# A change to a kernel

A Trainium2 kernel in raw Bass. Each change is traced through the code before it is run; then its result is given, and at the end why.

## The inputs

From the reference program:

~~~python
kernel_name = 'mk_decoder_preln_d1_seqx_r4_597c94'
~~~

The reference program's inputs, by name, type and shape:

~~~text
x: float32 [16, 256, 256]
ctx_1024: float32 [16, 256, 256]
mask_BxS2_bf0: bool [16, 256]
L0_attn_W_qk: float32 [256, 256]
L0_attn_W_v: float32 [256, 256]
L0_attn_alibi_slope: float32 [1]
L0_xattn_wq: float32 [256, 256]
L0_xattn_wk: float32 [256, 256]
L0_xattn_wv: float32 [256, 256]
L0_xattn_wfc: float32 [256, 256]
L0_ffn_w_gate: float32 [256, 8]
L0_ffn_w_gate_up: float32 [8, 256, 2048]
L0_ffn_w_down: float32 [8, 1024, 256]
~~~

## The kernel

This version passes the check below. Parts that the changes do not touch are left out, as marked.

~~~python
from contextlib import ExitStack
import numpy as np
import concourse.bass as bass
from concourse import mybir
F32 = mybir.dt.float32
F16 = mybir.dt.float16
U32 = mybir.dt.uint32
I32 = mybir.dt.int32
U8 = mybir.dt.uint8
ALU = mybir.AluOpType
ACT = mybir.ActivationFunctionType
AX = mybir.AxisListType
B, S, D = 16, 256, 256
P = 128
NT = S // P
NC = D // P
H, HD = 16, 16
HJ = H // 2
# ... lines 19 to 46 left out
WSCALE, RSCALE, ASCALE = 128.0, 32.0, 32.0
PSCALE, XSCALE = 128.0, 32.0
# ... lines 49 to 53 left out
def decoder_layer(nc, x, ctx_t_in, mask, mask_t_in, w_qk, w_v, slope, wq, wk, wv, wfc, w_gate, w_gu, w_down, out):
    with ExitStack() as stack:
        def sb(name, shape, dt=F32):
            return stack.enter_context(nc.sbuf_tensor(name, shape, dt))
        attention = ExitStack()
        def ab(name, shape, dt=F32):
            return attention.enter_context(nc.sbuf_tensor(name, shape, dt))
        def bank(name):
            return stack.enter_context(nc.psum_tensor(name, [P, 512], F32))
        def sem(name):
            return stack.enter_context(nc.semaphore(name))
        def sems(name, n=2):
            return [sem(f"{name}{i}") for i in range(n)]
# ... lines 67 to 82 left out
        wg_sb = sb("wg_sb", [P, NC, E])
        wg_split = sb("wg_split", [P, 2, NC, E], F16)
        WQK, WK, WV1, WQ, WV2, WFC = range(6)
        HI, LO = 0, 1
        x_res = sb("x_res", [P, B * NT, D])
# ... lines 88 to 93 left out
        sum1 = sb("sum1", [P, NT])
# ... lines 95 to 101 stand in the diff
        rstd3 = sb("rstd3", [P, NT])
# ... lines 103 to 198 left out
        q_lo = ab("q_lo", [P, NC, S], F16)
        k_hi = ab("k_hi", [P, NC, S], F16)
        k_lo = ab("k_lo", [P, NC, S], F16)
        w_split = ab("w_split", [P, 6, 2, NC, D], F16)
        Q_ROWS, MASK_ROW, MAX_ROW = 2 * HD, 6 * HD, 6 * HD + 1
        k_stack = ab("k_stack", [P, 2, 2, HJ, S], F16)
        q_stack = ab("q_stack", [P, 2, HJ, S], F16)
        v_aug = ab("v_aug", [P, 2, NT, H, 32])
# ... lines 207 to 215 stand in the diff
        wgu_sb, wd_sb = [], []
        for j in range(STREAMS):
            wgu_sb.append(sb(f"wgu_sb{j}", [P, 2, NC * 2 * F], F16))
            wd_sb.append(sb(f"wd_sb{j}", [P, 2, FC * D], F16))
        rows = sb("rows", [P, STREAMS, 2 * D], F16)
# ... lines 221 to 228 left out
        second = x_res[:].rearrange("p t d -> p (t d)").bitcast(F16)
# ... lines 230 to 237 left out
        s_ring = [bank(f"s_ring{i}") for i in range(2)]
        t_ring = [bank(f"t_ring{i}") for i in range(2)]
        pv = bank("pv")
        front = [bank(f"front{i}") for i in range(2)]
        tail = bank("tail")
# ... lines 243 to 247 left out
        def bank_v(n):
            return pv if isinstance(n, int) and n < 2 else front[0]
        down_banks = [s_ring[0], pv]
        consts_loaded, slope_loaded, gate_loaded = map(sem, "consts_loaded slope_loaded gate_loaded".split())
        raw_loaded = sems("raw_loaded", 6)
        pool_const = sem("pool_const")
        q_zeroed, mask_rows_set, alibi_set, alibi_masked = map(
            sem, "q_zeroed mask_rows_set alibi_set alibi_masked".split())
        w_hi = sem("w_hi")
        w_lo = sem("w_lo")
        mask_set = sem("mask_set")
        rows_set = sem("rows_set")
        x_loaded, ctx_loaded = sems("x_loaded"), sems("ctx_loaded")
        ln1_step, ln1_var, ln1_rstd, ln1_done = map(sem, "ln1_step ln1_var ln1_rstd ln1_done".split())
        ln2_step, ln2_var, ln2_rstd, ln2_done = map(sem, "ln2_step ln2_var ln2_rstd ln2_done".split())
        xnt_ps, xnt_sb, xnt_lo, q1_ps, q1_sb, v1_ps, v1_sb = map(
            sem, "xnt_ps xnt_sb xnt_lo q1_ps q1_sb v1_ps v1_sb".split())
        sc_ps, s1_step, nmax1_sb, p1_sb, rsum1_sb = map(sem, "sc_ps s1_step nmax1_sb p1_sb rsum1_sb".split())
        p1t_ps, p1t_sb, at_ps, x1_sb = map(sem, "p1t_ps p1t_sb at_ps x1_sb".split())
        xn2t_ps, xn2t_sb, xn2t_lo, ctxt_sb, ctxt_lo = map(sem, "xn2t_ps xn2t_sb xn2t_lo ctxt_sb ctxt_lo".split())
        q_ps, qhi_sb, qlo_sb, k_ps, khi_sb, klo_sb = map(sem, "q_ps qhi_sb qlo_sb k_ps khi_sb klo_sb".split())
        v2_ps, v2_sb = sem("v2_ps"), sem("v2_sb")
        k_stacked, q_stacked = sems("k_stacked"), sems("q_stacked")
        K_STACKS, Q_STACKS = 7, 4
# ... lines 272 to 278 stand in the diff
            sem, "xn3_hi xn3_lo xn3t_in gate_ps gate_step logits_sb gexp_sb".split())
        chosen_sb, rank_ps, place_step, rank_sb, entry_sb, pos_sb = map(
            sem, "chosen_sb rank_ps place_step rank_sb entry_sb pos_sb".split())
        scattered, entry_free, normed_out = sems("scattered"), sem("entry_free"), sems("normed_out")
        piece_in = sems("piece_in")
        piece_hi, piece_split, piece_out = map(sem, "piece_hi piece_split piece_out".split())
        slot_step, table_sb, fill_step = map(sem, "slot_step table_sb fill_step".split())
        entry_in, row_sb, place_sb, y_out = sems("entry_in", STREAMS), sem("row_sb"), sem("place_sb"), sem("y_out")
# ... lines 287 to 289 left out
        gu_ps, silu_sb, act_sb = map(sem, "gu_ps silu_sb act_sb".split())
        ahi_sb, alo_sb, down_ps, y0_sb, y1_sb, act_used = map(sem, "ahi_sb alo_sb down_ps y0_sb y1_sb act_used".split())
        zeroed, pads_out, stream_out, k_zeroed, ones_set = map(sem, "zeroed pads_out stream_out k_zeroed ones_set".split())
        act_passed, vec_passed, pool_passed, sp_passed = map(sem, "act_passed vec_passed pool_passed sp_passed".split())
# ... lines 294 to 309 left out
        def _(sp):
# ... lines 311 to 329 left out
            sp.dma_start(wg_sb[:], w_gate.rearrange("(c p) n -> p c n", p=P)).then_inc(gate_loaded, 16)
# ... lines 331 to 335 left out
            def store_normed(c, p):
                sp.wait_ge(xn3_lo, c + 2)
                sp.dma_start(normed[bass.ds(c * S, S)].rearrange("(t p) d -> p t d", p=P), xn3_h[:, p]
                             ).then_inc(normed_out[p], 16)
            def transpose_normed(c, p):
                sp.wait_ge(xn3_lo, c + 2)
                sp.sem_inc(sp_passed, 1)
                sp.wait_ge(gate_ps, c + 1)
# ... lines 344 to 349 stand in the diff
                for i in range(CHUNKS):
# ... lines 351 to 370 left out
            for p in range(2):
                sp.wait_ge(k_zeroed, p + 1)
                sp.dma_start(q_stack[MASK_ROW:MASK_ROW + 1, p], row_const[0:HJ, 0]).then_inc(rows_set, 16)
                for r in range(2):
                    sp.dma_start(k_stack[MAX_ROW + r:MAX_ROW + r + 1, p, r], row_const[0:HJ, 1]).then_inc(rows_set, 16)
            sp.wait_ge(mask_rows_set, 1)
            sp.dma_start(mask_rows, mask_h[:]).then_inc(rows_set, 16)
            for p in range(2):
                sp.sem_inc(normed_out[p], 16)
            sp.sem_inc(xn3t_in, 32)
            sp.wait_ge(zeroed, 1)
            sp.dma_start(normed[B * S:B * S + SLOT], xn3_h[:, 1, 0]).then_inc(pads_out, 16)
            sp.dma_start(out[B * S:B * S + SLOT], xn3_h[:, 1, 0].bitcast(F32)).then_inc(pads_out, 16)
# ... lines 384 to 411 left out
            def stack_max(s, p):
                sp.wait_ge(nmt_sb, s + 1)
# ... lines 414 to 422 left out
            def load_down(e, j, cond=None):
# ... lines 424 to 429 stand in the diff
                    load_next(b + 4, p)
# ... lines 431 to 493 left out
            def transpose_rows(j, g):
# ... lines 495 to 500 stand in the diff
            for j in range(STREAMS):
                entries_at(j, j)
            sp.wait_ge(piece_out, 16 * CHUNKS * B)
            first = expert(0)
            load_gate_up(first, 0)
# ... lines 506 to 508 left out
                entries_at(STREAMS + j, j)
# ... lines 510 to 515 stand in the diff
                if j == 2:
# ... lines 517 to 530 left out
            def slot(s, j, g, weights, ahead):
# ... lines 532 to 538 left out
                if ahead:
                    sp.wait_ge(row_sb, s + STREAMS + 1)
                    if isinstance(s, int) and s + 2 * STREAMS >= FULL:
# ... lines 542 to 547 stand in the diff
                    transpose_normed(B - 1, 1)
# ... lines 549 to 569 left out
        @block.gpsimd
# ... lines 571 to 576 stand in the diff
            def f_norm1(n, p):
# ... lines 578 to 580 left out
                pool.sem_inc(pool_passed, 1)
                for t in range(NT):
                    o = nc.gpsimd.tensor_scalar(xn[:, t], x_in[:, p, t], moments[:, 0, t, 0:1], rstd[:, 0, t:t + 1],
                                                ALU.subtract, ALU.mult)
# ... lines 585 to 635 left out
            def scatter_first(c, p, u):
                pool.wait_ge(scattered[1 - p], 64 * u + (FILL if p == 0 else 0))
                pool.sem_inc(entry_free, 1)
                pool.wait_ge(entry_sb, 2 * c + 2)
                pool.wait_ge(pos_sb, c + 1)
                pool.sem_inc(pool_passed, 1)
# ... lines 642 to 646 left out
            def rest(src, halves, ready, lo, n):
                pool.wait_ge(ready, n + 1)
                nc.gpsimd.tensor_tensor(halves[:, LO], src[:], halves[:, HI], ALU.subtract).then_inc(lo, 1)
            def xn_rest(n):
                rest(xn_t, xn_h, xnt_sb, xnt_lo, n)
            def ctx_rest(n):
                rest(ctx_t, ctx_h, ctxt_sb, ctxt_lo, n)
# ... lines 654 to 663 stand in the diff
                pool.sem_inc(pool_passed, 1)
                for c in range(0, CHUNK, LOCKED):
                    o = nc.gpsimd.tensor_tensor(w_halves[:, i, 1, c:c + LOCKED], w_scaled[:, i, c:c + LOCKED],
                                                w_halves[:, i, 0, c:c + LOCKED], ALU.subtract)
# ... lines 668 to 735 left out
            def gather(s, j, g):
# ... lines 737 to 740 left out
                pool.sem_inc(pool_passed, 1)
# ... lines 742 to 752 left out
            def scatter_results(s, j, g):
# ... lines 754 to 756 left out
                pool.sem_inc(pool_passed, 1)
# ... lines 758 to 790 left out
            for s in range(2 * STREAMS):
# ... lines 792 to 801 left out
                if s == 3:
                    xn3_rest(B - 1, 1)
                    pool.wait_ge(stream_out, 16 * B)
                    pool.wait_ge(pads_out, 32)
# ... lines 806 to 835 left out
        def _(act):
            def copy(to, frm):
                return nc.scalar.activation(to, frm, ACT.Copy)
            def as_chunks(bank_):
                return bank_[:].rearrange("p (c n) -> p c n", c=NC)
            act.wait_ge(ones_set, 1)
            for p in range(2):
                nc.scalar.activation(k_stack[:, p].rearrange("p r j q -> p (r j q)").bitcast(F32),
                                     ones[:, 0:1].to_broadcast([P, HJ * S]), ACT.Copy, scale=0.0).then_inc(k_zeroed, 1)
            def weight_hi(i):
                act.wait_ge(raw_loaded[i], 16)
                nc.scalar.activation(w_split[:, i, HI], w_raw[:, i], ACT.Copy, scale=PSCALE).then_inc(w_hi, 1)
            weight_hi(WQK)
            def f_xnt(n):
                act.wait_ge(xnt_ps, n + 1)
                nc.scalar.activation(xn_t[:], as_chunks(bank_a(n)), ACT.Copy, scale=XSCALE)
                nc.scalar.activation(xn_h[:, HI], as_chunks(bank_a(n)), ACT.Copy, scale=XSCALE).then_inc(xnt_sb, 1)
            def f_q1(n):
                act.wait_ge(q1_ps, n + 1)
                nc.scalar.activation(q1_t[:], as_chunks(bank_a(n)), ACT.Copy, scale=UNSCALE).then_inc(q1_sb, 1)
            def f_v1(n):
                act.wait_ge(v1_ps, n + 1)
                nc.scalar.activation(v1[:], as_chunks(bank_b(n)), ACT.Copy, scale=UNSCALE).then_inc(v1_sb, 1)
# ... lines 859 to 863 left out
            def f_probs_t(n):
                act.wait_ge(p1t_ps, n + 1)
                copy(p1_t[:], bank_a(n)[:, 0:3 * P].rearrange("p (b q) -> p b q", b=3)).then_inc(p1t_sb, 1)
            def f_xn2t(n):
                act.wait_ge(xn2t_ps, n + 1)
                nc.scalar.activation(xn2_t[:], as_chunks(bank_a(n)), ACT.Copy, scale=XSCALE)
                nc.scalar.activation(xn2_h[:, HI], as_chunks(bank_a(n)), ACT.Copy, scale=XSCALE).then_inc(xn2t_sb, 1)
            def f_ctxt(n, p, u):
# ... lines 872 to 875 left out
                nc.scalar.activation(ctx_h[:, HI], ctx_in[:, p], ACT.Copy, scale=XSCALE).then_inc(ctxt_sb, 1)
            def f_q(n, q, u):
# ... lines 878 to 880 left out
                nc.scalar.activation(q_hi[:], as_chunks(bank_b(n)), ACT.Copy, scale=HSCALE * UNSCALE).then_inc(qhi_sb, 1)
            def f_k(n, q, u):
# ... lines 883 to 885 left out
                nc.scalar.activation(k_hi[:], as_chunks(bank_b(n)), ACT.Copy, scale=UNSCALE).then_inc(khi_sb, 1)
            def f_v2(n, p):
# ... lines 888 to 894 stand in the diff
                nc.scalar.activation(nmax_t[:], s_ring[0][0:H, 0:S], ACT.Copy, scale=MAX_Q).then_inc(nmt_sb, 1)
            def h_exp(b, g, r):
# ... lines 897 to 899 left out
                elif r == 0 and g == 0:
                    act.wait_ge(mask_set, 1)
                act.sem_inc(act_passed, 1)
                nc.scalar.activation(probs_t[:, g % 2, r], t_ring[r][:].rearrange("p (j q) -> p j q", j=2),
                                     ACT.Exp, bias=mask_bias[:, g % 2, bass.ds(b, 1)]).then_inc(exp_sb, 1)
            def h_out(b, p, jp):
# ... lines 906 to 920 stand in the diff
            def split_hi(k, i, p, u):
                act.wait_ge(piece_in[p], 16 * CHUNKS * u)
                if isinstance(k, int) and k == 0:
                    act.wait_ge(w_lo, 2 * i + 2)
                elif i == 0:
                    act.wait_ge(piece_split, CHUNKS * k)
                    act.wait_ge(piece_out, 16 * CHUNKS * k)
                nc.scalar.activation(w_halves[:, i, 0], w_piece[:, p, i], ACT.Copy, scale=WSCALE)
                nc.scalar.activation(w_scaled[:, i], w_piece[:, p, i], ACT.Copy, scale=WSCALE).then_inc(piece_hi, 1)
# ... lines 930 to 985 left out
            def before_last():
# ... lines 987 to 1008 left out
# ... lines 1009 to 1014 stand in the diff
# ... lines 1015 to 1038 left out
                f_v2(1, 1)
# ... lines 1040 to 1048 stand in the diff
            def act_round(s, f):
# ... lines 1050 to 1055 left out
                copy(act_hi[:, f], act_t[:, f % 2]).then_inc(ahi_sb, 1)
# ... lines 1057 to 1070 left out
            def slot(s, j):
                first = isinstance(s, int) and s == 0
                for f in range(FP):
# ... lines 1074 to 1076 left out
                    nc.scalar.activation(silu_g[:, f % 2], gu_ring[f][:, 0:2 * SLOT], ACT.Silu,
                                         scale=1 / (WSCALE * RSCALE)).then_inc(silu_sb, 1)
# ... lines 1079 to 1086 left out
            act.wait_ge(nmt_sb, B)
# ... lines 1088 to 1111 left out
        def _(vec):
            def stats_of(src, st, step):
                vec.sem_inc(vec_passed, 1)
# ... lines 1115 to 1117 left out
            def aggregate(k, st, mo, step):
                vec.wait_ge(step, LN_STEPS * k + 1)
                vec.sem_inc(vec_passed, 1)
# ... lines 1121 to 1154 left out
            def f_sums(n):
                vec.wait_ge(p1_sb, n + 1)
                nc.vector.reciprocal(rsum1[:], sum1[:]).then_inc(rsum1_sb, 1)
# ... lines 1158 to 1174 left out
            def f_q(n):
                vec.wait_ge(qhi_sb, n + 1)
                nc.vector.scalar_tensor_tensor(q_lo[:], bank_b(n)[:].rearrange("p (c n) -> p c n", c=NC),
                                               HSCALE * UNSCALE, q_hi[:], ALU.mult, ALU.subtract).then_inc(qlo_sb, 1)
            def f_k(n):
                vec.wait_ge(khi_sb, n + 1)
                nc.vector.scalar_tensor_tensor(k_lo[:], bank_b(n)[:].rearrange("p (c n) -> p c n", c=NC), UNSCALE,
                                               k_hi[:], ALU.mult, ALU.subtract).then_inc(klo_sb, 1)
            def h_max(s, n0, n1):
                for n in range(n0, n1):
                    vec.wait_ge(s_ps, 16 * s + n + 1)
# ... lines 1186 to 1211 stand in the diff
                                               residual(c), ALU.mult, ALU.add).then_inc(x2_sb, 1)
# ... lines 1213 to 1217 left out
            def t_var3(c):
                vec.wait_ge(ln3_step, LN_STEPS * c + 2)
                nc.vector.tensor_scalar(var_eps3[:], moments3[:, :, 1], 1 / (RSCALE * RSCALE), EPS_LN / (RSCALE * RSCALE),
                                        ALU.mult, ALU.add).then_inc(ln3_var, 1)
# ... lines 1222 to 1226 left out
            def t_norm3(c):
                vec.wait_ge(xn3_lo, c + 1)
# ... lines 1229 to 1234 left out
            def t_shift(c):
                vec.wait_ge(gate_step, GATE_STEPS * c + 1)
                nc.vector.tensor_tensor(logits[:], gate_logits(), lmax[:].unsqueeze(2).to_broadcast([P, NT, E]),
                                        ALU.subtract).then_inc(logits_sb, 1)
# ... lines 1239 to 1244 left out
            def t_sum_recip(c):
                vec.wait_ge(gate_step, GATE_STEPS * c + 2)
                nc.vector.reciprocal(grec[:], gsum[:]).then_inc(gate_step, 1)
# ... lines 1248 to 1251 left out
            def t_top(c):
                vec.wait_ge(gate_step, GATE_STEPS * c + 4)
                vec.sem_inc(vec_passed, 1)
                for t in range(NT):
                    nc.vector.max(top_v[:, t], gprob[:, t]).then_inc(gate_step, 1)
            def t_top_index(c):
                vec.wait_ge(gate_step, GATE_STEPS * c + 6)
                vec.sem_inc(vec_passed, 1)
# ... lines 1260 to 1277 left out
            def t_den_recip(c):
                vec.wait_ge(gate_step, GATE_STEPS * c + 11)
                nc.vector.reciprocal(gdenr[:], gden1[:]).then_inc(gate_step, 1)
# ... lines 1281 to 1290 left out
            def t_rows(c, p):
                vec.wait_ge(entry_free, c + 1)
                vec.sem_inc(vec_passed, 1)
# ... lines 1294 to 1313 left out
            def t_next_row(c):
                vec.wait_ge(place_step, PLACE_STEPS * c + 1)
                nc.vector.tensor_tensor(next_row[:], next_row[:], tail[:, NT * E:(NT + 1) * E], ALU.add
                                        ).then_inc(rank_sb, 1)
# ... lines 1318 to 1330 left out
            def t_place(c, p):
# ... lines 1332 to 1334 left out
                t_pos(c)
# ... lines 1336 to 1345 stand in the diff
                if s:
# ... lines 1347 to 1425 left out
            nc.vector.memset(early_past[:], float(EARLY))
# ... lines 1427 to 1440 stand in the diff
                vec.wait_ge(w_hi, i + 1)
                nc.vector.scalar_tensor_tensor(w_split[:, i, LO], w_raw[:, i], PSCALE, w_split[:, i, HI],
                                               ALU.mult, ALU.subtract).then_inc(w_lo, 1)
            def query_zero():
                nc.vector.memset(q_stack[:], 0.0).then_inc(q_zeroed, 1)
            def masks():
                vec.wait_ge(consts_loaded, 16 * CONST_LOADS)
                nc.vector.tensor_scalar(mask_h[:], mask_u8[:], MASK_K, None, ALU.mult).then_inc(mask_rows_set, 1)
                nc.vector.tensor_scalar(mask_bias[:], mask_t8[:], MASK_BIAS, None, ALU.mult).then_inc(mask_set, 1)
            def alibi_scale():
                vec.wait_ge(slope_loaded, 16)
                vec.wait_ge(pool_const, 19)
                nc.vector.tensor_scalar(alibi[:], alibi[:], slope_sb[:, 0:1], None, ALU.mult).then_inc(alibi_set, 1)
            def fill_rows():
# ... lines 1455 to 1457 left out
                nc.vector.tensor_scalar(fill_i[:], fill_i[:], SLOT - 1, None, ALU.bitwise_and).then_inc(fill_step, 1)
# ... lines 1459 to 1464 stand in the diff
                weight_rest(0)
# ... lines 1466 to 1500 left out
                h_max(0, 7, 12)
# ... lines 1502 to 1510 stand in the diff
                step[0] += 1
                ins.then_inc(slot_step, 1)
                vec.wait_ge(slot_step, step[0])
            def count_rows(tokens):
                vec.wait_ge(rank_sb, tokens)
                then(nc.vector.tensor_tensor(count[:], next_row[0:1], region0[0:1], ALU.subtract))
# ... lines 1517 to 1622 left out
            def act_rest(s, f):
                vec.wait_ge(ahi_sb, FP * s + f + 1)
                nc.vector.tensor_tensor(act_lo[:, f], act_t[:, f % 2], act_hi[:, f], ALU.subtract).then_inc(alo_sb, 1)
            def slot_rows(s, j, g):
                vec.wait_ge(entry_in[j], 16 * g + (48 if isinstance(s, int) and s >= FULL else 16))
                vec.sem_inc(vec_passed, 1)
                nc.vector.tensor_copy(row_i[:, j:j + 1], slot_entry[:, bass.ds(s, 1), ROW]).then_inc(row_sb, 1)
            def slot_places(s, j):
                if not isinstance(s, int) or s >= STREAMS:
                    vec.wait_ge(y_out, 16 * (s - STREAMS + 1))
                vec.sem_inc(vec_passed, 1)
# ... lines 1634 to 1637 left out
            def result(s, j):
# ... lines 1639 to 1642 left out
                nc.vector.tensor_scalar(y_sb[:, j], down_banks[j % 2][:, 0:D], slot_gate[:, j:j + 1], None, ALU.mult
                                        ).then_inc(y1_sb, 1)
            def last_tail(s, f):
# ... lines 1646 to 1652 stand in the diff
                    t_norm3(B - 1)
# ... lines 1654 to 1663 left out
            def slot(s, j, g, more):
                first = isinstance(s, int) and s == 0
                for f in range(FP):
# ... lines 1667 to 1674 left out
                    if f == 2 and j % 2 == 0 and not first:
# ... lines 1676 to 1681 left out
                            slot_rows(s + STREAMS, j, g + 1)
# ... lines 1683 to 1689 stand in the diff
                h_max(b + 1, 0, 4)
# ... lines 1691 to 1697 left out
                h_max(b + 1, 12, 16)
# ... lines 1699 to 1705 stand in the diff
                t_logits(b - 1)
# ... lines 1707 to 1718 left out
        def _(pe):
            def transpose(to, frm):
                return nc.tensor.transpose(to, frm, ident[0:frm.shape[0], 0:frm.shape[0]])
            def transpose_tiles(bank_, src):
                for t in range(NT):
                    for c in range(NC):
                        o = transpose(bank_[:, c * S + t * P:c * S + (t + 1) * P], src[:, t, c * P:(c + 1) * P])
                return o
# ... lines 1727 to 1741 left out
            pe.sem_inc(gate_ps, 1)
            pe.wait_ge(pool_const, 19)
            def weights(n, w):
                if isinstance(n, int) and n == 0:
                    pe.wait_ge(w_lo, w + 1)
            def f_xnt(n):
                pe.wait_ge(ln1_done, n + 1)
                if not isinstance(n, int) or n > 1:
                    pe.wait_ge(v2_sb, n)
# ... lines 1751 to 1807 left out
            def f_v2(n):
                weights(n, WV2)
                weights(n, WFC)
                if isinstance(n, int) and n == 1:
                    pe.wait_ge(v2_sb, 1)
# ... lines 1813 to 1817 left out
            def h_scores(s, p, u, n0, n1):
                for n in range(n0, n1):
                    qt, j = n // HJ, n % HJ
                    later = not isinstance(s, int)
                    if n == 0:
                        pe.wait_ge(k_stacked[p], 16 * K_STACKS * (u + 1))
# ... lines 1824 to 1835 stand in the diff
                                             start=True, stop=True)
                    o.then_inc(s_ps, 1)
            def h_max(s):
                pe.wait_ge(smax, 16 * s + 16)
                for qt in range(NT):
                    o = transpose(s_ring[0][0:H, qt * P:(qt + 1) * P], nmax[:, qt].rearrange("p r j -> p (r j)"))
                o.then_inc(nmt_ps, 1)
            def h_scores_t(b, p, g, r):
                jp, kt = g // 2, g % 2
# ... lines 1845 to 1853 left out
            def h_values(b, p, g):
                jp, kt = g // 2, g % 2
                pe.wait_ge(exp_sb, 16 * b + 2 * g + 2)
                if g == 0:
                    pe.wait_ge(v2_sb, b + 1)
                if kt == 0 and (not isinstance(b, int) or b > 0 or jp >= 1):
                    pe.wait_ge(o_sb, 4 * b + jp)
                for r in range(2):
                    for jj in range(2):
                        q = 32 * (2 * r + jj)
                        o = nc.tensor.matmul(pv[q:q + 32, 0:S],
# ... lines 1865 to 1895 stand in the diff
                pe.wait_ge(xn3t_in, 16 * c + 48)
                products = [(r, w, k) for r, w in ((HI, HI), (LO, HI), (HI, LO)) for k in range(NC)]
                for t in range(NT):
                    for i, (r, w, k) in enumerate(products):
                        o = nc.tensor.matmul(tail[:, t * E:(t + 1) * E], xn3_t[:, t, NC * r + k], wg_split[:, w, k],
                                             start=(i == 0), stop=(i == len(products) - 1))
                o.then_inc(gate_ps, 1)
            def t_rank(c):
                pe.wait_ge(chosen_sb, c + 1)
                nc.tensor.matmul(tail[:, 0:NT * E], tri[:], chosen[:].rearrange("p t e -> p (t e)"),
                                 start=True, stop=False)
                nc.tensor.matmul(tail[:, E:2 * E], ones[:], chosen[:, 0], start=False, stop=True)
                nc.tensor.matmul(tail[:, NT * E:(NT + 1) * E], ones[:], chosen[:, 0], start=True, stop=False)
                nc.tensor.matmul(tail[:, NT * E:(NT + 1) * E], ones[:], chosen[:, 1], start=False, stop=True
# ... lines 1910 to 1921 stand in the diff
                    pe.wait_ge(max_stacked[p], 16 * h + 16)
                    h_scores_t(b, p, 0, 0)
# ... lines 1924 to 1931 stand in the diff
                    h_scores_t(b, p, 1, 0)
# ... lines 1933 to 1936 left out
                if c:
                    t_fc(b - 1)
# ... lines 1939 to 2020 left out
                if c:
# ... lines 2022 to 2033 stand in the diff
                h_scores(b + 1, q, h + p, 0, 2)
# ... lines 2035 to 2067 left out
                h_scores(b + 1, q, h + p, 14, 15)
# ... lines 2069 to 2074 stand in the diff
                f_k(0)
# ... lines 2076 to 2097 left out
                h_scores(0, 0, 0, 14, 16)
# ... lines 2099 to 2111 stand in the diff
                    pe.wait_ge(exp_sb, 16 * B - 3 + f)
                products = [(c, w, r) for c in range(NC) for w, r in ((HI, HI), (HI, LO), (LO, HI))]
# ... lines 2114 to 2132 left out
            def down(s, j, g, f):
                pe.wait_ge(alo_sb, FP * s + f + 1)
                if f == 0:
                    pe.wait_ge(wd_in[j], 16 * g + 16)
# ... lines 2137 to 2143 stand in the diff
                mixed = isinstance(s, int) and s >= FULL
# ... lines 2145 to 2155 left out
                for k in range(2):
                    for i, (a, w) in enumerate(products):
                        tile_ = 2 * f + k
                        o = nc.tensor.matmul(down_banks[j % 2][:, 0:D], a[:, f, k * SLOT:(k + 1) * SLOT],
                                             wd_sb[j][:, w, tile_ * D:(tile_ + 1) * D], start=(tile_ == 0 and i == 0),
                                             stop=(tile_ == FC - 1 and i == len(products) - 1))
                o.then_inc(down_ps if f == FP - 1 else act_used, 1)
# ... lines 2163 to 2172 stand in the diff
                if s == 4 and f == 1:
# ... lines 2174 to 2176 left out
            def slot(s, j, g):
# ... lines 2178 to 2180 left out
                for f in range(FP):
# ... lines 2182 to 2187 left out
                    elif not isinstance(s, int) or s > 0:
                        down(s - 1, (j - 1) % STREAMS, g - (0 if j else 1), FP - 2 + f)
# ... lines 2190 to 2197 stand in the diff
                    h_scores_t(b, 1, g, 0)
# ... lines 2199 to 2206 stand in the diff
                        t_fc_rest(b - 1)
# ... lines 2208 to 2226 left out
def kernel(x, ctx_1024, mask_BxS2_bf0, L0_attn_W_qk, L0_attn_W_v, L0_attn_alibi_slope, L0_xattn_wq, L0_xattn_wk,
           L0_xattn_wv, L0_xattn_wfc, L0_ffn_w_gate, L0_ffn_w_gate_up, L0_ffn_w_down):
    import concourse.bacc as bacc
# ... lines 2230 to 2238 stand in the diff
    aps = {k: nc.dram_tensor(f"in_{k}", v.shape, mybir.dt.from_np(v.dtype), kind="ExternalInput").ap()
           for k, v in given.items()}
    out = nc.dram_tensor("out", (B * S + SLOT, D), F32, kind="ExternalOutput").ap()
    decoder_layer(nc, **aps, out=out)
    r = run_bass_kernel_spmd(nc, [{f"in_{k}": v for k, v in given.items()}], core_ids=[0])
    return r.results[0]["out"][:B * S].reshape(B, S, D)
~~~

## The check

Each version is built for the chip and then run in the instruction-level simulator with its race detector on. The run must end, and the outputs must be finite and agree with the reference within bounds. A version can fail by a data race, a semaphore race, a deadlock, NaN or inf, wrong values, a read of memory that it has not written, or a refusal by the build. The simulator fills memory that was never written with NaN and refuses most reads of bytes that still belong to an earlier tile. The race detector takes semaphore waits and drains, with what follows from them, as order. Queue order serves between TensorE's matmuls and transposes, except in the row-tile case below; on another engine it does not order a compute instruction's write after an earlier compute instruction's read, whatever the distance. It also counts as data races, when nothing orders them, two engines on one PSUM bank and 32-partition quadrant, reads included; two matmuls from different row tiles of one tiling mode into one bank and quadrant; and two Pool instructions in which different Q7 cores both read or both write the same 16 partitions, the cores being counted from each operand's start partition. A wait on an engine's compute instruction covers its earlier compute instructions. Most reads of SBUF or PSUM bytes last written under another tensor's name are refused, padding included.

## Change 1, to the kernel above

~~~diff
--- before.py
+++ after.py
@@ -95,7 +95,6 @@
         rsum1 = sb("rsum1", [P, NT])
         nmax = sb("nmax", [P, NT, 2, HJ])
         nmax_t = sb("nmax_t", [H, S], F16)
-        rden = sb("rden", [P, NT, HJ // 2, 4])
         stats3 = sb("stats3", [P, NT, 6])
         moments3 = sb("moments3", [P, NT, 2])
         var_eps3 = sb("var_eps3", [P, NT])
@@ -207,9 +206,9 @@
         probs_t = ab("probs_t", [P, 2, 2, 2, S])
         o_nh = ab("o_nh", [P, 2, NC, S], F16)
         o_t = ab("o_t", [P, 2, HJ // 2, S])
-        o_n = ab("o_n", [P, NT, D])
-        o_nt = ab("o_nt", [P, NC, S])
-        xn3 = o_n
+        o_num = ab("o_num", [P, NC, S])
+        o_den = ab("o_den", [P, NC, S])
+        xn3 = o_den[:].rearrange("p c q -> p (c q)").rearrange("p (t d) -> p t d", t=NT)
         xn3_h = ab("xn3_h", [P, 2, NT, 2 * D], F16)
         xn3_t = ab("xn3_t", [P, NT, 2 * NC, P], F16)
         attention.close()
@@ -272,7 +271,7 @@
         s_ps, smax, nmt_ps, nmt_sb = map(sem, "s_ps smax nmt_ps nmt_sb".split())
         max_stacked = sems("max_stacked")
         st_ps, exp_sb, pv_ps, o_sb = map(sem, "st_ps exp_sb pv_ps o_sb".split())
-        oq_ps, on_step, on_sb, ont_ps, ont_sb, ont_lo = map(sem, "oq_ps on_step on_sb ont_ps ont_sb ont_lo".split())
+        on_in, on_step, on_sb, ont_sb, ont_lo = map(sem, "on_in on_step on_sb ont_sb ont_lo".split())
         fc_ps, x2_sb, ln3_step, ln3_var, ln3_rstd, ln3_done = map(
             sem, "fc_ps x2_sb ln3_step ln3_var ln3_rstd ln3_done".split())
         xn3_hi, xn3_lo, xn3t_in, gate_ps, gate_step, logits_sb, gexp_sb = map(
@@ -344,6 +343,17 @@
                 sp.sem_inc(sp_passed, 1)
                 sp.dma_start_transpose(xn3_t[:].rearrange("p t a n -> p (t a) n"),
                                        xn3_h[:, p].rearrange("p t d -> p (t d)")).then_inc(xn3t_in, 16)
+            def fetch_out(c, p):
+                sp.wait_ge(o_sb, 4 * c + 4)
+                sp.sem_inc(sp_passed, 1)
+                sp.wait_ge(ont_lo, c + 1)
+                sp.sem_inc(sp_passed, 1)
+                sp.dma_start(o_num[:].rearrange("p c q -> p (c q)"),
+                             o_t[0:P:2, p].rearrange("p j q -> p (j q)")).then_inc(on_in, 16)
+                sp.wait_ge(xn3_lo, c + 1)
+                sp.sem_inc(sp_passed, 1)
+                sp.dma_start(o_den[:].rearrange("p c q -> p (c q)"),
+                             o_t[1:P:2, p].rearrange("p j q -> p (j q)")).then_inc(on_in, 16)
             def load_pieces(b, k, p):
                 if not isinstance(b, int) or b >= 2:
                     sp.wait_ge(piece_hi, CHUNKS * (b - 1))
@@ -424,6 +434,8 @@
                 sp.dma_start(wd_sb[j][:], down_split[bass.ds(e, 1)].rearrange("e p a n -> p (e a) n"), cond=cond
                              ).then_inc(wd_in[j], 16)
             def iteration(b, p, h, c, t, s, f, n):
+                if c and f:
+                    fetch_out(b - 1, 1 - p)
                 if n:
                     load_pieces(b + 3, h + 1 + p, 1 - p)
                 if f and (not isinstance(b, int) or b + 4 < B):
@@ -495,6 +507,7 @@
                 sp.wait_ge(rows_in[j], 16 * g + 16)
                 sp.sem_inc(sp_passed, 1)
                 sp.dma_start_transpose(rows_t[:, j], rows[:, j]).then_inc(rows_t_in[j], 16)
+            fetch_out(B - 3, 1)
             sp.wait_ge(table_sb, 1)
             sp.wait_ge(scattered[1], 64 * (EARLY_TOKENS // 2) + 16)
             sp.wait_ge(scattered[0], 64 * (EARLY_TOKENS - EARLY_TOKENS // 2))
@@ -510,6 +523,7 @@
             sp.wait_ge(max_stacked[1], 16 * (B // 2))
             load_down(first, 0)
             sp.wait_ge(exp_sb, 16 * (B - 1))
+            fetch_out(B - 2, 0)
             transpose_rows(0, 0)
             transpose_rows(1, 0)
             for j in range(1, STREAMS):
@@ -542,6 +556,7 @@
                         half_entries_at(s + 2 * STREAMS, j)
                     else:
                         entries_at(s + 2 * STREAMS, j)
+            fetch_out(B - 1, 1)
             for s in range(2 * STREAMS):
                 if s == 2:
                     store_stream(B - 1)
@@ -571,6 +586,7 @@
         def _(pool):
             pool.sem_inc(entry_free, 1)
             pool.sem_inc(xn3_lo, 1)
+            pool.sem_inc(ont_lo, 1)
             def rsqrt_norm1(n):
                 pool.wait_ge(ln1_var, n + 1)
                 nc.gpsimd.tensor_tensor(rstd[:, 0], var_eps[:, 0], half_neg[:], ALU.pow).then_inc(ln1_rstd, 1)
@@ -654,10 +670,10 @@
             def xn2_rest(n):
                 rest(xn2_t, xn2_h, xn2t_sb, xn2t_lo, n)
             def out_rest(c):
-                rest(o_nt, o_nh, ont_sb, ont_lo, c)
+                rest(o_num, o_nh, ont_sb, ont_lo, c)
             def xn3_rest(c, p):
                 pool.wait_ge(xn3_hi, c + 1)
-                nc.gpsimd.tensor_tensor(xn3_h[:, p, :, D:2 * D], xn3[:], xn3_h[:, p, :, 0:D], ALU.subtract
+                nc.gpsimd.tensor_tensor(xn3_h[:, p, :, D:2 * D], xn3, xn3_h[:, p, :, 0:D], ALU.subtract
                                         ).then_inc(xn3_lo, 1)
             def split_lo(k, i):
                 pool.wait_ge(piece_hi, CHUNKS * k + i + 1)
@@ -888,7 +904,7 @@
                 act.wait_ge(v2_ps, n + 1)
                 if not isinstance(n, int) or n >= 2:
                     act.wait_ge(pv_ps, 8 * n - 8)
-                nc.scalar.activation(v_aug[:, p, :, :, 0:HD], bank_v(n)[:].rearrange("p (t h d) -> p t h d", t=NT, h=H),
+                nc.scalar.activation(v_aug[:, p, :, :, 0:2 * HD:2], bank_v(n)[:].rearrange("p (t h d) -> p t h d", t=NT, h=H),
                                      ACT.Copy, scale=UNSCALE).then_inc(v2_sb, 1)
             def h_max(s):
                 act.wait_ge(nmt_ps, s + 1)
@@ -906,15 +922,14 @@
                 act.wait_ge(pv_ps, 8 * b + 2 * jp + 2)
                 copy(o_t[:, p, jp], pv[:, 0:S]).then_inc(o_sb, 1)
             def t_ont(c):
-                act.wait_ge(ont_ps, c + 1)
-                nc.scalar.activation(o_nt[:], as_chunks(tail), ACT.Copy, scale=XSCALE)
-                nc.scalar.activation(o_nh[:, HI], as_chunks(tail), ACT.Copy, scale=XSCALE).then_inc(ont_sb, 1)
+                act.wait_ge(on_sb, c + 1)
+                copy(o_nh[:, HI], o_num[:]).then_inc(ont_sb, 1)
             def t_xn3(c, p, u):
                 act.wait_ge(ln3_done, c + 1)
                 act.wait_ge(normed_out[p], 16 * u + 16)
                 act.wait_ge(xn3t_in, 16 * c + 16)
                 act.sem_inc(act_passed, 1)
-                copy(xn3_h[:, p, :, 0:D], xn3[:]).then_inc(xn3_hi, 1)
+                copy(xn3_h[:, p, :, 0:D], xn3).then_inc(xn3_hi, 1)
             def t_gate(c):
                 act.wait_ge(logits_sb, c + 1)
                 nc.scalar.activation(gexp[:], logits[:], ACT.Exp, scale=1 / (RSCALE * PSCALE)).then_inc(gexp_sb, 1)
@@ -1009,6 +1024,11 @@
                 t_gate(b - 1)
                 h_out(b, p, 3)
                 h_max(b + 1)
+            def gate_hi():
+                act.wait_ge(gate_loaded, 16)
+                nc.scalar.activation(wg_split[:, HI], wg_sb[:], ACT.Copy, scale=PSCALE).then_inc(w_hi, 1)
+            def pads_ready():
+                act.wait_ge(pads_out, 32)
             def first_fronts():
                 weight_hi(1)
                 f_ctxt(0, 0, 0)
@@ -1040,9 +1060,8 @@
                 split_hi(1, 1, 1, 1)
                 split_hi(1, 2, 1, 1)
                 f_xn2t(1)
-                act.wait_ge(gate_loaded, 16)
-                nc.scalar.activation(wg_split[:, HI], wg_sb[:], ACT.Copy, scale=PSCALE).then_inc(w_hi, 1)
-                act.wait_ge(pads_out, 32)
+                gate_hi()
+                pads_ready()
                 h_max(0)
                 f_q(1, 0, 1)
             attention_loop(act, first_fronts, iteration)
@@ -1186,26 +1205,15 @@
                     nc.vector.tensor_reduce(nmax[:, n // HJ, :, n % HJ],
                                             s_ring[n % 2][:].rearrange("p (r k) -> p r k", r=2),
                                             AX.X, ALU.max, negate=True).then_inc(smax, 1)
-            def query_major(bank_):
-                return bank_[:].rearrange("p (j c w) -> p j c w", j=HJ // 2, w=32)
-            def t_recip(c, qt, bank_):
-                vec.wait_ge(oq_ps, 2 * c + qt + 1)
-                nc.vector.reciprocal(rden[:, qt], query_major(bank_)[:, :, :, HD]).then_inc(on_step, 1)
-            def t_divide(c, qt, bank_):
-                if qt == 0:
-                    vec.wait_ge(xn3_lo, c + 1)
-                vec.wait_ge(on_step, 2 * c + qt + 1)
-                for r in range(2):
-                    m = nc.vector.tensor_tensor(
-                        o_n[:, qt, r * P:(r + 1) * P].rearrange("p (j c d) -> p j c d", c=2, d=HD),
-                        query_major(bank_)[:, :, 2 * r:2 * r + 2, 0:HD],
-                        rden[:, qt, :, 2 * r:2 * r + 2].unsqueeze(3).to_broadcast([P, HJ // 2, 2, HD]), ALU.mult)
-                m.then_inc(on_sb, 1)
-            def t_norm(c, first, second):
-                t_recip(c, 0, first)
-                t_recip(c, 1, second)
-                t_divide(c, 0, first)
-                t_divide(c, 1, second)
+            def t_recip(c):
+                vec.wait_ge(on_in, 32 * c + 32)
+                nc.vector.reciprocal(o_den[:], o_den[:]).then_inc(on_step, 1)
+            def t_divide(c):
+                vec.wait_ge(on_step, c + 1)
+                nc.vector.scalar_tensor_tensor(o_num[:], o_num[:], XSCALE, o_den[:], ALU.mult, ALU.mult).then_inc(on_sb, 1)
+            def t_norm(c):
+                t_recip(c)
+                t_divide(c)
             def t_add(c):
                 vec.wait_ge(fc_ps, c + 1)
                 nc.vector.scalar_tensor_tensor(residual(c), tail[:].rearrange("p (t d) -> p t d", t=NT), UNSCALE,
@@ -1336,10 +1344,8 @@
                 t_pos_i(c, p)
             def iteration(b, p, h, c, t, s, f, n):
                 if c:
-                    t_recip(b - 1, 0, s_ring[0])
-                    t_recip(b - 1, 1, s_ring[1])
-                    t_divide(b - 1, 0, s_ring[0])
-                    t_divide(b - 1, 1, s_ring[1])
+                    t_recip(b - 1)
+                    t_divide(b - 1)
                 if n:
                     f_stats1(b + 3, 1 - p, h + 1 + p)
                     f_aggr1(b + 3)
@@ -1427,14 +1433,12 @@
             nc.vector.memset(early_used[:], 0.0)
             nc.vector.memset(odd_row[:], float(DUMMY))
             nc.vector.memset(xn3_h[:, 1, 0], 0.0).then_inc(zeroed, 1)
-            nc.vector.memset(v_aug[:, 0], 0.0).then_inc(slot_step, 1)
+            nc.vector.memset(v_aug[:, 0], 1.0).then_inc(slot_step, 1)
             f_stats1(0, 0, 0)
             f_aggr1(0)
             f_var1(0)
             def value_ones():
-                nc.vector.memset(v_aug[:, 1], 0.0).then_inc(slot_step, 1)
-                vec.wait_ge(slot_step, 2)
-                nc.vector.memset(v_aug[:, :, :, :, HD:HD + 1], 1.0)
+                nc.vector.memset(v_aug[:, 1], 1.0).then_inc(slot_step, 1)
             def first_norm():
                 normalise(x_in[:, 0], xn, 0, moments[:, 0], rstd[:, 0], ln1_rstd, ln1_done)
             def weight_rest(i):
@@ -1459,6 +1463,10 @@
                 vec.wait_ge(fill_step, 2)
                 nc.vector.tensor_scalar(fill[:, :, ROW], fill_i[:], float(B * S), None, ALU.add
                                         ).then_inc(fill_step, 1)
+            def gate_lo():
+                vec.wait_ge(w_hi, 7)
+                nc.vector.scalar_tensor_tensor(wg_split[:, LO], wg_sb[:], PSCALE, wg_split[:, HI], ALU.mult,
+                                               ALU.subtract).then_inc(w_lo, 1)
             def first_fronts():
                 value_ones()
                 first_norm()
@@ -1502,9 +1510,7 @@
                 f_norm2(1)
                 h_max(0, 12, 16)
                 f_q(1)
-                vec.wait_ge(w_hi, 7)
-                nc.vector.scalar_tensor_tensor(wg_split[:, LO], wg_sb[:], PSCALE, wg_split[:, HI], ALU.mult, ALU.subtract
-                                               ).then_inc(w_lo, 1)
+                gate_lo()
             attention_loop(vec, first_fronts, iteration)
             step = [2]
             def then(ins):
@@ -1646,7 +1652,7 @@
                 if s == 0 and f == 2:
                     t_place(B - 2, 0)
                 if s == 1 and f == 0:
-                    t_norm(B - 1, tail, pv)
+                    t_norm(B - 1)
                 if s == 2 and f == 2:
                     t_stream(B - 1)
                 if s == 2 and f == 3:
@@ -1683,7 +1689,7 @@
                 act_rest(s, FP - 1)
             def last_maxima():
                 b = B - 2
-                t_norm(b - 1, tail, s_ring[1])
+                t_norm(b - 1)
                 early_table(0)
                 early_table(1)
                 early_table(2)
@@ -1699,7 +1705,7 @@
                 t_choose(b - 1, 1)
             def last_attention():
                 b = B - 1
-                t_norm(b - 1, front[0], s_ring[1])
+                t_norm(b - 1)
                 t_place(b - 2, 1)
                 t_stream(b - 1)
                 t_norm3(b - 1)
@@ -1824,12 +1830,8 @@
                         pe.wait_ge(q_stacked[p], 16 * Q_STACKS * (u + 1))
                     if n >= 2:
                         pe.wait_ge(smax, 16 * s + n - 1)
-                    elif n == 0 and (later or 1 < s < B - 1):
-                        pe.wait_ge(on_sb, 2 * s - 3)
-                    elif n == 0 and s > 0:
+                    elif n == 0 and (later or s > 0):
                         pe.wait_ge(nmt_sb, s)
-                    elif n == 1 and (later or s > 1):
-                        pe.wait_ge(on_sb, 2 * s - 2)
                     for r in range(2):
                         o = nc.tensor.matmul(s_ring[n % 2][:, r * S:(r + 1) * S],
                                              q_stack[:, p, j, qt * P:(qt + 1) * P], k_stack[:, p, r, j],
@@ -1865,31 +1867,13 @@
                                              v_aug[:, p, kt, HJ * r + 2 * jp + jj],
                                              probs_t[:, g % 2, r, jj], start=(kt == 0), stop=(kt == 1))
                 o.then_inc(pv_ps, 1)
-            def t_half(c, p, qt, bank_):
-                pe.wait_ge(o_sb, 4 * c + 4)
-                if not isinstance(c, int) or c < B - 3:
-                    if qt == 0:
-                        pe.wait_ge(nmt_sb, c + 2)
-                elif c == B - 2:
-                    pe.wait_ge(v2_sb, B)
-                elif c > 0:
-                    pe.wait_ge(rank_sb, c)
-                for jp in range(HJ // 2):
-                    o = transpose(bank_[:, jp * P:(jp + 1) * P], o_t[:, p, jp, qt * P:(qt + 1) * P])
-                o.then_inc(oq_ps, 1)
-            def t_queries(c, p, second):
-                t_half(c, p, 0, tail)
-                t_half(c, p, 1, second)
-            def t_ont(c):
+            def t_fc(c):
                 if not isinstance(c, int) or c > 0:
                     pe.wait_ge(rank_sb, c)
-                pe.wait_ge(on_sb, 2 * c + 2)
-                transpose_tiles(tail, o_n).then_inc(ont_ps, 1)
-            def t_fc(c):
                 pe.wait_ge(ont_sb, c + 1)
                 project(tail, o_nh, WFC, 0, OF_HI, start=True)
             def t_fc_rest(c):
-                pe.wait_ge(ont_lo, c + 1)
+                pe.wait_ge(ont_lo, c + 2)
                 project(tail, o_nh, WFC, 0, OF_LO, stop=True)
                 project(tail, o_nh, WFC, 1, OF_HI + OF_LO, start=True, stop=True).then_inc(fc_ps, 1)
             def t_gate(c):
@@ -1910,12 +1894,8 @@
                                  ).then_inc(rank_ps, 1)
             def iteration(b, p, h, c, t, s, f, n):
                 q = 1 - p
-                if c:
-                    t_half(b - 1, q, 0, s_ring[0])
                 if f:
                     f_xnt(b + 2)
-                if c:
-                    t_half(b - 1, q, 1, s_ring[1])
                 if f:
                     f_k(b + 2)
                 if t:
@@ -1924,8 +1904,6 @@
                     h_scores_t(b, p, 0, 1)
                 if f:
                     f_q1(b + 2)
-                if c:
-                    t_ont(b - 1)
                 if f:
                     f_k_rest(b + 2)
                 if t:
@@ -2022,12 +2000,9 @@
                     t_rank(b - 1)
             def before_last():
                 b, p, q, h = B - 2, 0, 1, B // 2 - 1
-                t_half(b - 1, q, 0, tail)
-                t_half(b - 1, q, 1, s_ring[1])
                 pe.wait_ge(max_stacked[p], 16 * h + 16)
                 h_scores_t(b, p, 0, 0)
                 h_scores_t(b, p, 0, 1)
-                t_ont(b - 1)
                 h_scores_t(b, p, 1, 0)
                 t_fc(b - 1)
                 h_scores_t(b, p, 1, 1)
@@ -2069,6 +2044,8 @@
                 h_values(b, p, 7)
                 h_scores(b + 1, q, h + p, 15, 16)
                 h_max(b + 1)
+            def gate_ready():
+                pe.wait_ge(w_lo, 7)
             def first_fronts():
                 f_xnt(0)
                 f_q1(0)
@@ -2099,13 +2076,13 @@
                 f_q(1)
                 h_max(0)
                 f_q_rest(1)
-                pe.wait_ge(w_lo, 7)
+                gate_ready()
             attention_loop(pe, first_fronts, iteration)
             def gate_up(s, j, f):
                 if not isinstance(s, int) or s > 0:
                     pe.wait_ge(act_sb, FP * (s - 1) + f + 1)
                 elif f == 0:
-                    pe.wait_ge(on_sb, 2 * B - 2)
+                    pe.wait_ge(v2_sb, B)
                 elif f == 1:
                     pe.wait_ge(qlo_sb, B)
                 else:
@@ -2137,7 +2114,7 @@
                     if isinstance(s, int) and s == 0:
                         pe.wait_ge(nmt_sb, B)
                     elif isinstance(s, int) and s == 1:
-                        pe.wait_ge(on_sb, 2 * B)
+                        pe.wait_ge(o_sb, 4 * B)
                     else:
                         pe.wait_ge((y0_sb, y1_sb)[j % 2], 2 * g + j // 2)
                 products = ((act_hi, HI), (act_lo, HI), (act_hi, LO))
@@ -2163,10 +2140,6 @@
             def last_tail(s, f):
                 if s == 0 and f == 1:
                     t_rank(B - 2)
-                if s == 0 and f == 3:
-                    t_queries(B - 1, 1, pv)
-                if s == 1 and f == 1:
-                    t_ont(B - 1)
                 if s == 2 and f == 1:
                     t_fc(B - 1)
                     t_fc_rest(B - 1)
@@ -2190,8 +2163,6 @@
             before_last()
             def last_attention():
                 b = B - 1
-                t_half(b - 1, 0, 0, front[0])
-                t_half(b - 1, 0, 1, s_ring[1])
                 t_rank(b - 2)
                 pe.wait_ge(max_stacked[1], 16 * (B // 2))
                 for g in range(HJ):
@@ -2199,8 +2170,6 @@
                     h_scores_t(b, 1, g, 1)
                     if g > 0:
                         h_values(b, 1, g - 1)
-                    if g == 1:
-                        t_ont(b - 1)
                     if g == 2:
                         t_fc(b - 1)
                     if g == 3:
@@ -2230,9 +2199,11 @@
     from concourse.bass_utils import run_bass_kernel_spmd
     def by_head(w):
         return w.T.reshape(D, 2, HJ // 2, 2, HD).transpose(0, 3, 1, 4, 2).reshape(D, D)
+    def by_pair(w):
+        return w.T.reshape(2, 2, 2, 2, HD, D).transpose(2, 0, 3, 4, 1, 5).reshape(D, D)
     given = {"x": x, "ctx_t_in": np.swapaxes(ctx_1024, 1, 2), "mask": mask_BxS2_bf0, "mask_t_in": mask_BxS2_bf0.T,
              "w_qk": L0_attn_W_qk, "w_v": L0_attn_W_v.T, "slope": L0_attn_alibi_slope, "wq": by_head(L0_xattn_wq),
-             "wk": by_head(L0_xattn_wk), "wv": L0_xattn_wv.T, "wfc": L0_xattn_wfc.T, "w_gate": L0_ffn_w_gate,
+             "wk": by_head(L0_xattn_wk), "wv": L0_xattn_wv.T, "wfc": by_pair(L0_xattn_wfc), "w_gate": L0_ffn_w_gate,
              "w_gu": L0_ffn_w_gate_up, "w_down": L0_ffn_w_down}
     given = {k: np.ascontiguousarray(v) for k, v in given.items()}
     nc = bacc.Bacc("TRN2", target_bir_lowering=False, num_devices=1)
~~~

### Trace

1. The diff in order.
   - `rden` goes. `o_n`, `o_nt` become `o_num`, `o_den`, and `xn3` becomes a view of `o_den`.
   - `oq_ps`, `ont_ps` go and `on_in` arrives.
   - SP gains `fetch_out` (reads `o_t`; writes `o_num`, `o_den`), called in `iteration` and for B-3, B-2, B-1.
   - Pool seeds `ont_lo` with 1, and `out_rest` reads `o_num`.
   - ACT: `f_v2` writes every second column of `v_aug`; `t_ont` reads `o_num`; `gate_hi`, `pads_ready` are wrappers.
   - VectorE: `t_recip`, `t_divide` work in SBUF; `v_aug` is filled with 1.0; `gate_lo` is a wrapper.
   - PE: `t_half`, `t_queries` and the old `t_ont` go. Waits change in `h_scores`, `t_fc`, `t_fc_rest`, `gate_up` and the down wait.
   - Host: `wfc` is permuted by `by_pair`.

2. Layout of the values. `v_aug` is 1.0 everywhere, then `v_aug[:, p, :, :, 0:2 * HD:2]` takes 16 of 32 columns. A matmul into `pv[q:q+32]`, q = 32(2r+jj), therefore gives numerator d at partition q+2d and the denominator at q+2d+1. All 128 partitions of `o_t` are written, so nothing unwritten is read. Every odd row is a positive exponential sum, so the reciprocal is as safe as the old one.

3. Does the DMA pair them properly? Source `o_t[0:P:2, p]` is 64 partitions by 1024, destination 128 by 512, 65,536 elements each. Source row s = 16(2r+jj)+d fills destination rows 2s (jp 0,1) and 2s+1 (jp 2,3), with c = jp % 2. The odd rows land identically in `o_den`, so each numerator meets its own denominator.
   Both patterns step partitions in dim 0 only, as the Trainium skill's DMA page requires of an SBUF side. The slowest dims 64 and 128 both divide by 16. Whether the builder accepts [64,1024] against [128,512] is not printed. The passing code copies `row_const[0:HJ, 0]`, several partitions, into one row of `q_stack`, so differing partition counts are already accepted there; the general case is a residual risk.

4. Host order. Head = 8r+2jp+jj and jp = 2h+c, so `reshape(2,2,2,2,HD,D)` has axes r, h, c, jj, d, n. `transpose(2,0,3,4,1,5)` gives c, r, jj, d, h, n: row 128c + 64r + 32jj + 2d + h. Step 3 puts the element at chunk c, partition 32(2r+jj)+2d+h. Example r=1, jj=0, d=3, h=1: both give 71. The old argument was `L0_xattn_wfc.T`, and `by_pair` begins with `w.T`. The values match.

5. Scale. `t_divide` multiplies by XSCALE, so ACT copies without a scale, and the low half is `o_num - o_nh[HI]`. `UNSCALE` in `t_add` still fits. All operands are SBUF fp32/fp16 starting at partition 0.

6. Can `fetch_out(c)` overwrite live data? `o_num`: `ont_lo >= c+1`. With the seed, value 1 passes c=0; for c=5, value 6 means `out_rest(4)` ended, and that waited on `ont_sb`, hence on ACT's copy. `o_den`: `xn3_lo >= c+1` means `xn3_rest(c-1)` ended, which followed `xn3_hi` and so ACT's read. The next writer after `t_recip(c)`, `t_norm3(c)`, sits behind `fc_ps`, `x2_sb` and LN3, all after `on_sb(c)`. Ordered.

7. `on_in`: two DMAs add 32 per c and VectorE waits for `32 * c + 32`, the full total. DMA c+1 starts only after `ont_lo >= c+2`, itself after that wait, so no increment of another trip can fill the count. The skill's shared-semaphore warning concerns partial counts; here all issued increments are required. Last trip c=15: 512.

8. Can ACT rewrite `o_t[:, p]` at b while fetch b-2 reads it? `h_out(b)` waits only on `pv_ps`. ACT already ran `t_ont(b-2)` in the preceding iteration, waiting `on_sb >= b-1`, which follows `on_in` of b-2. Covered, b=2 and b=15 included.

9. `o_nh` against PE reads of c-1: ACT's write follows `on_sb(c)`, the second fetch, `xn3_lo >= c+1`, LN3 of c-1 and `fc_ps(c-1)`. Pool's LO write follows `ont_sb`. `t_fc_rest` waits `c + 2`, right with the seed: c=0 needs 2, the seed plus `out_rest(0)`.

10. PSUM. `h_scores` n=0 waits `nmt_sb >= s`, so ACT has read `s_ring[0]` of s-1. At n=1, `s_ring[1]` last held n=15 of s-1; PE waited `smax >= 16s` inside `h_max(s-1)`. With the transposes gone no other reader stands there. `t_fc` inherits the `rank_sb >= c` wait, protecting `tail`. At c=15 that needs 15, given by `t_place(B-2)` in slot 0, while `t_fc(B-1)` is in slot 2.
    `gate_up` f=0 waits `v2_sb >= B`, the last `front[0]` reader through `bank_v`. Down at s=1 writes `pv` after `o_sb >= 4B`, ACT's last read. Down at s=0 keeps `nmt_sb >= B`.

11. Does SP's blocking close a cycle? In iteration b it waits for `h_out(b-1,3)`, `out_rest(b-2)` and `xn3_rest(b-2)`, all work of iteration b-1, whose prefetches SP issued earlier. For B-3 the fetch precedes `wait_ge(table_sb, 1)`, while VectorE runs `t_norm(B-3)` before `early_table`. B-2 is fetched after `exp_sb >= 16(B-1)`, before any result of `last_attention` is needed. B-1 is fetched before the SP slot loop, and VectorE needs it at s=1. The parities 1, 0, 1 match 13, 14, 15. Some SP lines around these are left out; the printed ones give no cycle.

12. Initial fills. VectorE memsets `v_aug[:, 1]` before `first_norm`; ACT's v2 write follows PE work that waited on `ln1_done`, which covers earlier VectorE instructions. Increments of `slot_step` total 2, matching `step = [2]`; the removed wait only separated the zero fill from the ones, and no second fill remains.

13. Overlays. `o_num` and `o_den` are 2048 B each, like the old pair, so later offsets hold relative to one another. `rden` frees 128 B before both regions and moves them together. `xn3` moves up by 2048 B to bytes still followed by the live `xn3_h` and `xn3_t`; weights overlaid from below do not gain reach.

14. Weighing: no race, cycle or wrong index emerges. The riskiest new access is the DMA into `o_den`, closed by `sp.wait_ge(xn3_lo, c + 1)`; the remaining doubt is the builder's view of the unequal DMA shapes, and unseen SP order. The forecast is a pass.

Verdict before the run: it passes the check (chance of passing: 82 in 100).

### Result

The version passed the check.

## Why change 1 passed

A near version deadlocked:

~~~text
DeadlockException: Deadlock detected!
simulate(): machine quiescent with 54 timeline(s) still parked — deadlock:
  core 0 I-10217: parked on SemWait { wait: SyncWait { sync_type: semaphore, id: 164, ant_name: Some("smax"), wait_mode: sem_ge_imm, wait_value: Some(241), wait_reg: None }, receive_overhead_ns: 29 }
  core 0 I-3960: parked on SemWait { wait: SyncWait { sync_type: semaphore, id: 181, ant_name: Some("ln3_var"), wait_mode: sem_ge_imm, wait_value: Some(14), wait_reg: None }, receive_overhead_ns: 35 }
~~~

From that version to this one:

~~~diff
--- before.py
+++ after.py
@@ -1434,10 +1434,10 @@
             nc.vector.memset(odd_row[:], float(DUMMY))
             nc.vector.memset(xn3_h[:, 1, 0], 0.0).then_inc(zeroed, 1)
-            nc.vector.memset(v_aug[:, 0], 1.0)
+            nc.vector.memset(v_aug[:, 0], 1.0).then_inc(slot_step, 1)
             f_stats1(0, 0, 0)
             f_aggr1(0)
             f_var1(0)
             def value_ones():
-                nc.vector.memset(v_aug[:, 1], 1.0)
+                nc.vector.memset(v_aug[:, 1], 1.0).then_inc(slot_step, 1)
             def first_norm():
                 normalise(x_in[:, 0], xn, 0, moments[:, 0], rstd[:, 0], ln1_rstd, ln1_done)
~~~

The easiest place to break was a counter, not the new data path. The old `v_aug` zero fills each carried `.then_inc(slot_step, 1)`. The wait on value 2 between the zeros and the ones goes, since filling with 1.0 needs no second write, but the total of 2 is still consumed later: `step = [2]`, then `step[0] += 1`, `ins.then_inc(slot_step, 1)` and `vec.wait_ge(slot_step, step[0])`. The first `then` waits for 3: two fills plus its own increment. This version keeps both increments.

The near version drops them, so that wait finds 1 and the VectorE queue stops for ever. The message fits. `smax` at least 241 is `16 * s + n - 1` for s = 15, n = 2, the PE waiting for a maximum of the last batch. `ln3_var` at least 14 is batch 13, likely the Pool's rsqrt. Both are VectorE outputs due after `t_norm(b - 1)` and `early_table(0)` in `last_maxima`. The message does not print the `slot_step` wait itself; that link is likely, and comes from the code.

The new path is held by `sp.wait_ge(ont_lo, c + 1)` and `sp.wait_ge(xn3_lo, c + 1)` before the two DMAs, and by VectorE waiting for the full `32 * c + 32`.

On a chip. No chip run of this version is shown, and a pass in the simulator leaves that open.

The trace in hindsight. The forecast was right. Step 12 met the deciding point: the two `slot_step` increments match `step = [2]`, and the removed wait had no second fill left to order. Steps 3, 4, 6 and 7 close the new DMAs, the permutation and the totals, and their numbers recount: row 71, value 6, total 512. The result settles the doubt in step 3 over unequal DMA shapes, as far as the build and simulator go, and the SP order in step 11. Steps 8, 10, 11 and 13 leaned partly on left-out lines: the ACT order within an iteration, `gu_ring`, the SP lines around the fetches, and the overlays.

To carry over. When a change removes a wait or a fill, recount every later absolute wait on the semaphore those lines incremented, including one kept in a Python counter such as `step = [2]`.
